# A change to a kernel

A Trainium2 kernel in raw Bass. Each change is traced through the code before it is run; then its result is given, and at the end why.

## The inputs

The reference program's inputs, by name, type and shape:

~~~text
x: float32 [6250, 256]
src: int32 [100000]
dst: int32 [100000]
edge_weight: float32 [100000]
L0_gnn_eps: float32 [1]
L0_gnn_W1: float32 [256, 256]
L0_gnn_b1: float32 [256]
L0_gnn_g1: float32 [256]
L0_gnn_be1: float32 [256]
L0_gnn_W2: float32 [256, 256]
L0_gnn_b2: float32 [256]
L0_gnn_g2: float32 [256]
L0_gnn_be2: float32 [256]
L0_ffn_Wr: float32 [256, 8]
L0_ffn_br: float32 [8]
L0_ffn_ln_g: float32 [8, 256]
L0_ffn_ln_b: float32 [8, 256]
L0_ffn_W1: float32 [8, 256, 1024]
L0_ffn_b1: float32 [8, 1024]
L0_ffn_W2: float32 [8, 1024, 256]
L0_ffn_b2: float32 [8, 256]
L1_gnn_c1_w1: float32 [256, 256]
L1_gnn_c1_b1: float32 [256]
L1_gnn_c1_w2: float32 [256, 256]
L1_gnn_c1_b2: float32 [256]
L1_gnn_c1_g: float32 [256]
L1_gnn_c1_b: float32 [256]
L1_gnn_bn1_g: float32 [256]
L1_gnn_bn1_b: float32 [256]
L1_gnn_c2_w1: float32 [256, 256]
L1_gnn_c2_b1: float32 [256]
L1_gnn_c2_w2: float32 [256, 256]
L1_gnn_c2_b2: float32 [256]
L1_gnn_c2_g: float32 [256]
L1_gnn_c2_b: float32 [256]
L1_gnn_bn2_g: float32 [256]
L1_gnn_bn2_b: float32 [256]
L1_ffn_sW1: float32 [256, 256]
L1_ffn_sb1: float32 [256]
L1_ffn_sW2: float32 [256, 128]
L1_ffn_sb2: float32 [128]
L1_ffn_sW3: float32 [128, 256]
L1_ffn_sb3: float32 [256]
L1_ffn_eW1: float32 [4, 256, 128]
L1_ffn_eb1: float32 [4, 128]
L1_ffn_eW2: float32 [4, 128, 64]
L1_ffn_eb2: float32 [4, 64]
L1_ffn_eW3: float32 [4, 64, 256]
L1_ffn_eb3: float32 [4, 256]
L1_ffn_gW: float32 [256, 4]
L1_ffn_gb: float32 [4]
~~~

## The kernel

This version passes the check below. Parts that the changes do not touch are left out, as marked.

~~~python
from contextlib import ExitStack
import numpy as np
import concourse.bass as bass
from concourse import mybir
F32 = mybir.dt.float32
I32 = mybir.dt.int32
I16 = mybir.dt.int16
BF16 = mybir.dt.bfloat16
ALU = mybir.AluOpType
ACT = mybir.ActivationFunctionType
AX = mybir.AxisListType
P = 128
# ... lines 13 to 15 left out
NB = 50
# ... lines 17 to 22 left out
SRC, DST, WEIGHT = range(3)
# ... lines 24 to 58 left out
KC = NA * G
STREAMS = ((0, 2), (1, 4), (4, 6))
CUTS = (0, NEAR, NEAR + HALF, NA)
NEAR_LOOPS, FAR_LOOPS = NEAR // 2, HALF
TOP = max(t0 + w for t0, w in STREAMS)
# ... lines 64 to 66 left out
ZW = 800
# ... lines 68 to 103 left out
def pair_rows(c, s):
    t0, w = STREAMS[s]
    return c.pair_dram[s][0:NB * P * w, :].rearrange("(p n) d -> p (n d)", p=P)
# ... lines 107 to 118 left out
def add_pairs(pool, c, f, n, r, k, before):
# ... lines 120 to 128 left out
    pool.indirect_dma_start(c.pair_dram[1 + s], bass.IndirectOffsetOnAxis(ap=goal[:, j:j + 1], axis=0),
# ... lines 130 to 139 left out
def prepare(nc, c, a):
    def run(block, sb, sem):
# ... lines 142 to 166 left out
        def _(sp):
# ... lines 168 to 180 left out
            sp.dma_start(c.eps[:], a["L0_gnn_eps"][None, :].to_broadcast([P, 1])).then_inc(c.eps_in, 16)
# ... lines 182 to 193 left out
        def _(act):
            act.wait_ge(zero_made, 1)
            act.copy(c.zeros, zero[:, 0:1].to_broadcast([P, ZERO])).then_inc(blank, 1)
            act.wait_ge(blank, 1)
            act.wait_ge(c.x_in[1], 16 * (X_PART // 4))
            for k in range(1, COPIES):
                act.dma_start(c.sum_dram[k].rearrange("(p n r) d -> p n (r d)", p=P, r=ZERO // D),
                              c.zeros[:, None, :].to_broadcast([P, SUM_ROWS * D // P // ZERO, ZERO])).then_inc(c.blanked[k], 16)
            act.dma_start(c.sum_dram[0][NB * P:SUM_ROWS, :], c.zeros[:, 0:D]).then_inc(c.blanked[0], 16)
        @block.gpsimd
        def _(pool):
# ... lines 205 to 222 left out
            pool.memset(high[:], float(P * STREAMS[0][1] - 1)).then_inc(bounds_set, 1)
            pool.wait_ge(bounds_set, 2)
            ends = [(t0 * P, (t0 + w) * P - 1) for t0, w in STREAMS[1:]] + [(-1, N)]
# ... lines 226 to 251 left out
        def _(dve):
# ... lines 253 to 267 left out
            keys = turned[DST].rearrange("r (h e) -> r h e", h=2)
            dve.tensor_reduce(range_f[:, :, 0], keys, AX.X, ALU.min).then_inc(v, 1)
            dve.tensor_reduce(range_f[:, :, 1], keys, AX.X, ALU.max).then_inc(v, 1)
# ... lines 271 to 282 left out
            for h in range(2):
                tt(range_rows[:, 0:NG * 2].rearrange("k (h r w) -> k h r w", h=2, w=2)[:, h],
                   range_f[:, h, None, :].to_broadcast([GR, GR, 2]), c.ident[0:GR, 0:GR, None].to_broadcast([GR, GR, 2]), ALU.mult).then_inc(v, 1)
# ... lines 286 to 323 left out
def load_lane(eng, c, g, h):
    eng.dma_start(lanes_of(c, h), c.src_dram[bass.ds(g * GE, GE)][None, :].to_broadcast([P, GE])).then_inc(c.lane_in[h], 16)
def scattered_sum(nc, c, a):
# ... lines 327 to 329 left out
    def run(block, sb, sem):
# ... lines 331 to 366 left out
        keys, local, weight, other_key = [af[:, at + i * KC:at + (i + 1) * KC] for i in range(4)]
# ... lines 368 to 378 left out
        blank_rows = af[:, at:at + ZW]
        assert at + ZW <= PROW
# ... lines 381 to 385 left out
        keys_set, keys_turned, keys_copied, half_made, key_out, rows_blank = (
            sem(n) for n in ("keys_set", "keys_turned", "keys_copied", "half_made", "key_out", "rows_blank"))
# ... lines 388 to 391 left out
        DW = STREAMS[0][1]
# ... lines 393 to 397 left out
        DENSE_STEPS = 5
        DENSE_FROM = NJ - NJ // DENSE_STEPS
        assert DW * P == D and NJ % DENSE_STEPS == 0 and DENSE_FROM > NEAR_LOOPS + 1
        near_ready, near_free, far_out = ([sem(f"{n}{r}") for r in range(2)] for n in ("near_ready", "near_free", "far_out"))
        near_added, near_clear, near_blanked = sem("near_added"), sem("near_clear"), sem("near_blanked")
# ... lines 403 to 411 left out
                return LOOPS * UN + h
            at = nc.s_assert_within(first + i, 0, LOOPS - (h > 0), skip_runtime_bounds_check_because=ROUNDS_OR_NONE)
            return at * UN + h
        def tiles_of(eng, g, n):
            _, ends = nc.values_load_multi_w_load_instructions(
                c.dst_ranges[0:1, bass.ds(g * 2, n * 2)], engines=[eng], min_val=0, max_val=FULL + 1,
                skip_runtime_bounds_check_because=CLAMPED)
            return [(nc.s_assert_within(ends[2 * u], 0, FULL, skip_runtime_bounds_check_because=CLAMPED), ends[2 * u + 1])
                    for u in range(n)]
        def within(b):
            return nc.s_assert_within(b, 0, FULL, skip_runtime_bounds_check_because=CLAMPED)
        def in_order(eng, first, ahead_of, now, after=lambda n: None, beside=lambda i, h, side: None, ranges=None):
            def tiles(i, n=UN):
                return tiles_of(ranges, group_at(first, i, 1) - 1, n)
            def step(i, h, ends):
                nxt = ends[h + 1] if h + 1 < len(ends) else None
                ahead_of(i + (h + 1) // UN, (h + 1) % UN, nxt)
                now(i, h, ends[h])
            left = loops_left(eng)
            ends = tiles(0, UN + 1)
            ahead_of(0, 0, ends[0])
            for h in range(UN):
                step(0, h, ends)
                after(h + 1)
                beside(0, h, "keys")
            for lo, hi, side in ((1, NEAR_LOOPS + 1, "both"), (NEAR_LOOPS + 1, DENSE_FROM, "far"), (DENSE_FROM, NJ, "dense")):
                with eng.Fori(lo, hi) as i:
                    ends = tiles(i, UN + 1)
                    for h in range(UN):
                        step(i, h, ends)
                        beside(i, h, side)
            with eng.Fori(NJ, left) as i:
                ends = tiles(i, UN + 1)
                for h in range(UN):
                    step(i, h, ends)
            ends = tiles_of(ranges, LOOPS * UN, TAIL)
            for h in range(TAIL):
                if h + 1 < TAIL:
                    ahead_of(left, h + 1, ends[h + 1], LOOPS * UN + h + 1)
                now(left, h, ends[h], LOOPS * UN + h)
        def side_groups(i, side):
            near = [(0, r, (i - 1) * 2 + r, r * 3) for r in range(2)]
            far = [(1, r, (i - 1) * 2 + (NEAR + r), 1 + r * 3) for r in range(2)]
            return {"both": near + far, "far": far, "dense": far, "keys": []}[side]
        assert FAR_LOOPS == NJ - 1 and NEAR == 2 * NEAR_LOOPS and HALF == FAR_LOOPS and 2 * FAR_LOOPS == NA - NEAR
        @block.sync
        def _(sp):
            first = first_loop(sp)
            def lane(i, h):
                take(sp, lane_free[h % LR])
                load_lane(sp, c, group_at(first, i, h), h)
            for h in range(LR):
                load_lane(sp, c, first * UN + h, h)
            load_w(sp, c, 0, a["L0_gnn_W1"])
            load_w(sp, c, 1, a["L0_gnn_W2"])
            sp.dma_start(c.router_w[:], a["L0_ffn_Wr"].rearrange("(k p) n -> p k n", p=P)).then_inc(c.router_in, 16)
            sp.dma_start(c.router_b[:], a["L0_ffn_br"][None, :].to_broadcast([P, E8])).then_inc(c.router_in, 16)
            def key_lane(r, g):
                take(sp, key_lane_free[r])
                sp.dma_start(key_lanes[r], c.key_dram[bass.ds(g * GE, GE)][None, :].to_broadcast([P, GE])).then_inc(key_lane_in[r], 16)
            def blank_pairs(i, s, per, n):
                sp.dma_start(pair_rows(c, s)[:, bass.ds((i * per + n) * ZW, ZW)], blank_rows).then_inc(pairs_blanked, 16)
            def both(i, blank=None, start=0):
                for h in range(start, UN):
                    lane(i, h)
                    if h == 1:
                        key_lane(0, (i - 1) * 2)
                    if h == 2:
                        key_lane(1, (i - 1) * 2 + NEAR)
                    if h == 4:
                        key_lane(0, (i - 1) * 2 + 1)
                    if h == 5:
                        key_lane(1, (i - 1) * 2 + (NEAR + 1))
                    if blank is not None and h < 5:
                        s = 1 + h % 2 if h < 4 else 2
                        blank_pairs(blank, s, 1 + s, h // 2)
            def load_matrix(i, h):
                b, r = (i - DENSE_FROM) * DENSE_STEPS + h, h % 2
                take(sp, matrix_free[r])
                sp.dma_start(matrix[r], pair_rows(c, 0)[:, bass.ds(b * 2 * D, 2 * D)]).then_inc(matrix_in[r], 16)
# ... lines 492 to 503 stand in the diff
                lane(1, h)
            sp.wait_ge(half_made, 1)
# ... lines 506 to 515 stand in the diff
                if s:
                    sp.dma_start(c.pair_dram[s][NB * P * w:, :], blank_rows[:, 0:P]).then_inc(pairs_blanked, 16)
            both(1, start=LR)
            BLANKS = NB * P // (2 * ZW) * 4
            assert BLANKS == 16 and 2 + BLANKS == NEAR_LOOPS and [w for t0, w in STREAMS[1:]] == [4, 6]
            with sp.Fori(2, NEAR_LOOPS) as i:
                both(i, blank=i - 2)
            both(NEAR_LOOPS)
            with sp.Fori(NEAR_LOOPS + 1, DENSE_FROM) as i:
                far(i)
            sp.wait_ge(near_added, 16 * NEAR * G)
            sp.wait_ge(begun[2], 16)
            with sp.Fori(DENSE_FROM, NJ) as i:
                far(i, dense=True)
            left = loops_left(sp)
            with sp.Fori(NJ, left) as i:
                for h in range(UN):
                    lane(i, h)
            for h in range(TAIL):
                lane(None, h)
            sp.wait_ge(cols, 1)
            for lo, w, at in ((0, KD, 0), (KD * E8, KD, KD), (2 * KD * E8, KH, 2 * KD)):
                sp.dma_start(c.expert_dram[:, :, at:at + w].rearrange("e p w -> p e w"),
                             c.pcol[:, P + lo:P + lo + E8 * w].rearrange("p (e w) -> p e w", w=w)).then_inc(record_out, 16)
            sp.wait_ge(record_out, 48)
            sp.wait_ge(pairs_blanked, 16 * (2 + 5 * BLANKS))
        @block.gpsimd
        def _(pool):
            def first_adds(h):
                take(pool, msg_ready[h % LR])
                for j in range(G):
                    at, n = h * G + j, h * G + j - COPIES
                    before = [w for w in range(at) if homes[w] == homes[at]]
                    if before:
                        pool.wait_ge(added[before[-1]], 16)
                    else:
                        pool.wait_ge(c.blanked[homes[at]], 16)
                    if n >= 0 and n not in before:
                        pool.wait_ge(added[n], 16)
                    if homes[at] == 0 and not before:
                        for w in begun:
                            pool.wait_ge(w, 16)
                    pool.sem_inc(msg_free[n // G % LR], 1)
                    pool.indirect_dma_start(c.sum_dram[homes[at]],
                                            bass.IndirectOffsetOnAxis(ap=idx[:, h % LR, j:j + 1], axis=0),
                                            msg[:, h % LR * G + j, :], None, compute_op=ALU.add).then_inc(added[at], 16)
            def near_add(i, n):
                r, j = n // G % 2, n % G
                done = (i - 1) * (2 * G) + n
                if j == 0:
                    take(pool, near_ready[r])
                if not isinstance(done, int) or done:
                    pool.wait_ge(near_added, done * 16)
                    pool.sem_inc(near_clear, 1)
                    if j == 0:
                        pool.sem_inc(near_free[1 - r], 1)
                if isinstance(done, int) and done == 0:
                    pool.wait_ge(near_blanked, 32)
                goals = near_rec[r][:, j // 2, 2 * P:REC].bitcast(I32)
                pool.indirect_dma_start(c.pair_dram[0], bass.IndirectOffsetOnAxis(ap=goals[:, j % 2:j % 2 + 1], axis=0),
                                        near_rec[r][:, j // 2, j % 2 * P:(j % 2 + 1) * P], None, compute_op=ALU.add).then_inc(near_added, 16)
            def add_rows(i, h, near=()):
                take(pool, msg_ready[h % LR])
                for j in range(G):
                    at, n = h * G + j, h * G + j - COPIES
                    if n >= 0:
                        pool.wait_ge(added[n], i * 16 + 16)
                    else:
                        pool.wait_ge(added[n + NS], i * 16)
                    pool.sem_inc(msg_free[n // G % LR], 1)
                    pool.indirect_dma_start(c.sum_dram[at % COPIES],
                                            bass.IndirectOffsetOnAxis(ap=idx[:, h % LR, j:j + 1], axis=0),
                                            msg[:, h % LR * G + j, :], None, compute_op=ALU.add).then_inc(added[at], 16)
                    if at % 3 == 2 and at // 3 in near:
                        near_add(i, at // 3 - 2)
            pool.wait_ge(grown_ready, 1)
            tiles, rows = first_rows[1]
            for t in tiles:
                ins = pool.tensor_scalar(rows[:, (t - tiles[0]) * D:(t - tiles[0] + 1) * D], c.X[:, t, :], grown[:, t:t + 1], None, ALU.mult)
            chain(pool, ins, spread)
# ... lines 596 to 606 left out
            with pool.Fori(NEAR_LOOPS + 2, left) as i:
                for h in range(UN):
                    add_rows(i, h)
            for h in range(TAIL):
                add_rows(left, h)
            pool.wait_ge(near_added, 16 * NEAR * G)
            for n in range(NS):
                pool.wait_ge(added[n], left * 16 + 16 * (n < TAIL * G))
        @block.scalar
        def _(act):
            def scale_mix(b, s):
                take(act, mixed[s])
                take(act, coef_free[s])
                chain(act, act.activation(coef[s], mix[s][:], ACT.Copy, scale=c.rstd[:, bass.ds(b, 1)]), small)
                act.sem_inc(coef_ready[s], 1)
                act.sem_inc(pick_free[s], 1)
                act.sem_inc(mix_free[s], 1)
            def ahead_of(i, h, ends, g=None):
                scale_mix(ends[0], h % 2)
            def now(i, h, ends, g=None):
                s, r = h % 2, h % LR
                lo, hi = ends
                with act.If(lo + 1 < hi):
                    with act.Fori(lo + 1, hi) as b:
                        scale_mix(within(b), 2)
                take(act, msg_free[r], G)
                take(act, goal_ready[r])
                act.copy(idx[:, r, :], goal[:, r, :])
                take(act, fetched[s])
                for q in range(2):
                    ins = act.activation(msg[:, r * G + q * 2:r * G + q * 2 + 2, :].rearrange("p j d -> p (j d)"), out[s][q][:], ACT.Copy)
                chain(act, ins, small)
                act.sem_inc(out_free[s], 1)
                act.sem_inc(same_free[r], 1)
                act.sem_inc(msg_ready[r], 1)
            def x_beside(i, h):
                if h == 0:
                    act.copy(x_rows[:], c.X[:, bass.ds(i * 2, 2), :]).then_inc(x_rows_ready, 1)
                if h == 2:
                    take(act, x_turned)
                    act.copy(x_cols[:], seven[:].rearrange("p (a n) -> p a n", n=P)).then_inc(x_cols_ready, 1)
                if h == 5:
                    take(act, x_summed)
                    act.copy(c.x_router[:, bass.ds(i * 2, 2), :], seven[:, 0:2 * E8].rearrange("p (t e) -> p t e", e=E8)).then_inc(x_read, 1)
            def side_beside(i, h, side):
                for kind, r, g, at in side_groups(i, side):
                    if at != h - 1:
                        continue
                    rec, b = (near_rec, far_rec)[kind][r], kind * 2 + r
                    take(act, side_mixed)
                    if kind:
                        take(act, far_out[r], 16)
                    else:
                        take(act, near_free[r])
                    act.copy(rec[:, :, 2 * P:REC].bitcast(I32), goal_key[:, b, :].rearrange("p (h j) -> p h j", h=2))
                    chain(act, act.copy(rec[:, :, 0:2 * P], mix[2][:].rearrange("p (h w) -> p h w", h=2)), small)
                    act.sem_inc(mix_free[2], 1)
                    act.sem_inc(key_free[kind], 1)
                    act.sem_inc(goal_free[b], 1)
                    if kind:
                        act.dma_start(c.rec_dram[bass.ds(g - NEAR, 1)].rearrange("a h p w -> p (a h) w"), rec).then_inc(far_out[r], 16)
                    else:
                        act.sem_inc(near_ready[r], 1)
            def dense_beside(i, h):
                if h > 0:
                    b, r = (i - DENSE_FROM) * DENSE_STEPS + (h - 1), (h - 1) % 2
                    take(act, multiplied)
                    take(act, product_out[r], 16)
                    chain(act, act.copy(product[r], mix[2][:]), small)
                    act.sem_inc(mix_free[2], 1)
                    act.dma_start(c.near_dram[0:NB * P, :].rearrange("(p t) d -> p (t d)", t=NB)[:, bass.ds(b * 2 * D, 2 * D)], product[r]
                                  ).then_inc(product_out[r], 16)
                if h < DENSE_STEPS:
                    take(act, flipped)
                    for d in range(DW):
                        ins = act.activation(upright[h % 2][:, d * BLK:(d + 1) * BLK], mix[2][:, d * BLK:(d + 1) * BLK], ACT.Copy,
                                             scale=c.rstd[:, d:d + 1])
                    chain(act, ins, small)
                    act.sem_inc(mix_free[2], 1)
                    act.sem_inc(matrix_free[h % 2], 1)
# ... lines 687 to 700 stand in the diff
                    ins = act.activation(rows[:, (t - tiles[0]) * D:(t - tiles[0] + 1) * D], c.X[:, t, :], ACT.Copy, scale=grown[:, t:t + 1])
                chain(act, ins, small)
                act.dma_start(sums_at(tiles), rows[:, 0:len(tiles) * D]).then_inc(begun[n], 16)
            act.wait_ge(mean_ready[0], 1)
            centre(act, early)
            act.wait_ge(mean_ready[1], 1)
            centre(act, late_act)
            root(act, go, done, c.rstd)
            for s in range(3):
                act.sem_inc(coef_free[s], 1)
            for r in range(LR - 1):
                act.sem_inc(msg_free[r], G)
            if COPIES < G:
                act.sem_inc(msg_free[LR - 1], G - COPIES)
            take(act, scaled)
            act.wait_ge(centred, NB)
            act.wait_ge(grown_ready, 1)
            first_sum(2)
            for r in range(2):
                act.sem_inc(far_out[r], 16)
                act.sem_inc(near_free[r], 1)
                act.sem_inc(product_out[r], 16)
                act.sem_inc(matrix_free[r], 1)
            def first_ready():
                tiles, rows = first_rows[0]
                take(act, rows_scaled)
                act.dma_start(sums_at(tiles), rows[:, 0:len(tiles) * D]).then_inc(begun[0], 16)
            def fourth_sum():
                for k in range(COPIES):
                    act.wait_ge(c.blanked[k], 16)
                first_sum(3)
            in_order(act, first_loop(act), ahead_of, now, lambda n: (first_ready(), fourth_sum()) if n == 1 else None, beside=beside, ranges=mybir.EngineType.Activation)
            act.wait_ge(x_read, 1)
            for r in range(2):
                take(act, far_out[r], 16)
                take(act, product_out[r], 16)
        @block.tensor
        def _(pe):
            def mix_picks(h, s):
                take(pe, pick_ready[s])
                take(pe, mix_free[s])
                for j in range(G):
                    mm = pe.matmul(mix[s][:, j * P:(j + 1) * P], picks[s][:, j, :], same[h % LR][:, j, :], start=True, stop=True)
                mm.then_inc(mixed[s], 1)
            def rows_of(b, s, p, first):
                take(pe, coef_ready[p])
                for j in range(G):
                    mm = pe.matmul(out[s][j // 2][:, j % 2 * D:(j % 2 + 1) * D], coef[p][:, j * P:(j + 1) * P], tile_at(c.X, b),
                                   start=(first and j % 2 == 0), stop=True, skip_group_check=True)
                mm.then_inc(coef_free[p], 1)
            def ahead_of(i, h, ends, g=None):
                mix_picks(h, h % 2)
            def now(i, h, ends, g=None):
                s = h % 2
                lo, hi = ends
                take(pe, out_free[s])
                rows_of(lo, s, s, True)
                with pe.If(lo + 1 < hi):
                    with pe.Fori(lo + 1, hi) as b:
                        mix_picks(h, 2)
                        rows_of(within(b), s, 2, False)
                pe.matmul(out[s][1][0:32, 2 * D - 1:2 * D], c.blank[:], c.blank[:, 0:1], start=False, stop=True,
                          skip_group_check=True).then_inc(fetched[s], 1)
            pe.wait_ge(c.par_in, 16 * len(c.pat))
            for w in range(2):
                pe.transpose(c.ps[7][:, w * P:w * P + P], c.prow[:, w, :], c.ident[:]).then_inc(par_turned, 1)
            def x_beside(i, h):
                if h == 1:
                    take(pe, x_rows_ready)
                    take(pe, x_read)
                    for q in range(2):
                        for k in range(KD):
                            mm = pe.transpose(seven[:, (q * KD + k) * P:(q * KD + k + 1) * P], x_rows[:, q, k * P:(k + 1) * P], c.ident[:])
                    mm.then_inc(x_turned, 1)
                if h == 4:
                    take(pe, x_cols_ready)
                    pe.wait_ge(c.router_in, 32)
                    for q in range(2):
                        for k in range(KD):
                            mm = pe.matmul(seven[:, q * E8:(q + 1) * E8], x_cols[:, q * KD + k, :], c.router_w[:, k, :],
                                           start=(k == 0), stop=(k == KD - 1))
                    mm.then_inc(x_summed, 1)
            def side_beside(i, h, side):
                for kind, r, g, at in side_groups(i, side):
                    if at != h - 1:
                        continue
                    take(pe, side_ready[kind])
                    take(pe, mix_free[2])
                    for j in range(G):
                        mm = pe.matmul(mix[2][:, j * P:(j + 1) * P], same_key[kind][:, j, :], key_picks[kind][:, j, :], start=True, stop=True)
                    mm.then_inc(side_mixed, 1)
            def dense_beside(h):
                if h > 0:
                    r = (h - 1) % 2
                    take(pe, upright_ready[r])
                    take(pe, mix_free[2])
                    for q in range(2):
                        for d in range(DW):
                            mm = pe.matmul(mix[2][:, q * D:(q + 1) * D], upright[r][:, d * BLK + q * P:d * BLK + (q + 1) * P], c.X[:, d, :],
                                           start=(q == 0 and d == 0), stop=True, skip_group_check=True)
                    mm.then_inc(multiplied, 1)
                if h < DENSE_STEPS:
                    r = h % 2
                    take(pe, matrix_in[r], 16)
                    take(pe, mix_free[2])
                    for q in range(2):
                        for d in range(DW):
                            mm = pe.transpose(mix[2][:, d * BLK + q * P:d * BLK + (q + 1) * P], matrix[r][:, (q * DW + d) * P:(q * DW + d + 1) * P], c.ident[:])
# ... lines 809 to 817 stand in the diff
                    for b in range(3):
                        mm = pe.transpose(mix[2][0:KT, b * P:(b + 1) * P], keys[:, b * KT:(b + 1) * KT], c.ident[:])
                    mm.then_inc(keys_turned, 1)
            pe.wait_ge(cols, 1)
            pe.wait_ge(centred, NB)
            in_order(pe, first_loop(pe), ahead_of, now, beside=beside, ranges=mybir.EngineType.PE)
        @block.vector
        def _(dve):
            tt, ts = dve.tensor_tensor, dve.tensor_scalar
            first = first_loop(dve)
            def lane_firsts(i, h, g):
                r = h % LR
                lane = lanes_of(c, h)
                dve.wait_ge(c.lane_in[h], i * 16 + 16)
                take(dve, same_free[r])
                for j in range(G):
                    ins = dve.scalar_tensor_tensor(same[r][:, j, :], lane[:, j * P:(j + 1) * P], c.edges[:, SRC, bass.ds(g * G + j, 1)],
                                                   c.not_after[:], ALU.is_equal, ALU.mult, accum_out=seen[:, j:j + 1])
                chain(dve, ins, v)
                dve.sem_inc(lane_free[r], 1)
                chain(dve, dve.scalar_tensor_tensor(moved[:], seen[:], 1.5, c.other[:, bass.ds(g * G, G)], ALU.is_gt, ALU.mult), v)
                tt(goal[:, r, :], moved[:], c.row_of[:, bass.ds(g * G, G)], ALU.add).then_inc(goal_ready[r], 1)
            def pick(g, s, key):
                for j in range(G):
                    ins = ts(picks[s][:, j, :], c.iota[:], key(j), c.edges[:, WEIGHT, bass.ds(g * G + j, 1)], ALU.is_equal, ALU.mult)
                ins.then_inc(pick_ready[s], 1)
            def ahead_of(i, h, ends, g=None):
                g = group_at(first, i, h) if g is None else g
                lane_firsts(i, h, g)
                take(dve, pick_free[h % 2])
                pick(g, h % 2, lambda j: c.edges[:, DST, bass.ds(g * G + j, 1)])
            def now(i, h, ends, g=None):
                g = group_at(first, i, h) if g is None else g
                lo, hi = ends
                with dve.If(lo + 1 < hi):
                    with dve.Fori(lo + 1, hi) as b:
                        skip = nc.s_assert_within(b - lo, 1, FULL, skip_runtime_bounds_check_because=CLAMPED)
                        take(dve, pick_free[2])
                        chain(dve, ts(rest[:], c.edges[:, DST, bass.ds(g * G, G)], c.first[:, bass.ds(skip, 1)], None, ALU.subtract), v)
                        pick(g, 2, lambda j: rest[:, j:j + 1])
            def columns(t, s):
                return t[:, CUTS[s] * G:CUTS[s + 1] * G]
            def keys_first():
                firsts = c.dst_ranges[:, 0:2 * NA].rearrange("p (g w) -> p g w", w=2)[:, :, 0]
                by_group = lambda t: t.rearrange("p (g t) -> p g t", t=G)
                chain(dve, dve.tensor_copy(first_tile[:], firsts), v)
                chain(dve, dve.scalar_tensor_tensor(by_group(absolute), bcast(first_tile[:], G), float(P), by_group(c.edges[:, DST, 0:KC]),
                                                    ALU.mult, ALU.add), v)
                chain(dve, dve.tensor_copy(tile_i[:], absolute), v)
                chain(dve, ts(tile_i[:], tile_i[:], P.bit_length() - 1, None, ALU.logical_shift_right), v)
                chain(dve, dve.tensor_copy(tile_f[:], tile_i[:]), v)
            def keys_second():
                for s, (t0, w) in enumerate(STREAMS):
                    ts(columns(tile_f, s), columns(tile_f, s), float(t0), float(t0 + w - 1), ALU.max, ALU.min).then_inc(v, 1)
                    ts(spare_key[:, s:s + 1], c.node[:, 0:1], float(NB * P * w - MID), None, ALU.add).then_inc(v, 1)
                take(dve, v, 6)
                chain(dve, dve.scalar_tensor_tensor(local, tile_f[:], -float(P), absolute, ALU.mult, ALU.add), v)
                for s, (t0, w) in enumerate(STREAMS):
                    ts(columns(tile_f, s), columns(tile_f, s), -float(t0 + MID), None, ALU.add).then_inc(v, 1)
                take(dve, v, 3)
                for s, (t0, w) in enumerate(STREAMS):
                    dve.scalar_tensor_tensor(columns(keys, s), columns(c.row_of, s), float(w), columns(tile_f, s), ALU.mult, ALU.add).then_inc(v, 1)
                take(dve, v, 3)
                for s in range(3):
                    ts(columns(other_key, s), columns(keys, s), -1.0, spare_key[:, s:s + 1], ALU.mult, ALU.add).then_inc(v, 1)
                ts(weight, c.edges[:, WEIGHT, 0:KC], c.inside[:, 0:1], None, ALU.mult).then_inc(v, 1)
                take(dve, v, 4)
                dve.sem_inc(keys_set, 1)
            def keys_third():
                take(dve, keys_copied)
                dve.tensor_copy(key_half[0:KT], key_turned[0:KT, :].rearrange("c (b p) -> c b p", b=3)).then_inc(half_made, 1)
                for b in begun:
                    dve.wait_ge(b, 16)
                dve.memset(blank_rows, 0.0).then_inc(rows_blank, 1)
            def side_prepare(kind, r, g):
                b = kind * 2 + r
                take(dve, key_lane_in[kind], 16)
                take(dve, key_free[kind])
                for j in range(G):
                    ins = dve.scalar_tensor_tensor(same_key[kind][:, j, :], key_lanes[kind][:, j * P:(j + 1) * P], keys[:, bass.ds(g * G + j, 1)],
# ... lines 898 to 902 left out
                dve.scalar_tensor_tensor(goal_key[:, b, :], moved_key[:], float(MID), keys[:, bass.ds(g * G, G)], ALU.add, ALU.add)
# ... lines 904 to 907 left out
            def beside(i, h, side):
                for kind, r, g, at in side_groups(i, side):
                    if at == h:
                        side_prepare(kind, r, g)
                if side == "keys" and h == 1:
                    keys_first()
                if side == "keys" and h == 2:
                    keys_second()
                if side == "keys" and h == 5:
# ... lines 917 to 995 left out
def segment_sum(nc, c, edges, take_from, add_to, ranges, next_slot, next_w):
    def run(block, sb, sem):
# ... lines 998 to 1004 left out
        WA = [w * P for t0, w in STREAMS]
# ... lines 1006 to 1025 left out
        def _(sp):
            def step(t, d):
# ... lines 1028 to 1030 left out
                for s in range(len(STREAMS)):
                    sp.dma_start(step_rows[d][:, at:at + WA[s]], pair_rows(c, s)[:, bass.ds(t * WA[s], WA[s])]).then_inc(step_in[d], 16)
# ... lines 1033 to 1077 left out
        def _(pe):
# ... lines 1079 to 1104 left out
            assert STREAMS == ((0, 2), (1, 4), (4, 6)) and 1 <= LEFT <= RING and PER % DS == 0
# ... lines 1106 to 1120 left out
        def _(dve):
            def matrices(h, skip, s):
                cols = c.iota[:][:, None, :].to_broadcast([P, G, P])
                keys = edge[:, h, add_to, :][:, :, None].to_broadcast([P, G, P])
                if skip is None:
                    ins = dve.tensor_tensor(hot[:, s], cols, keys, ALU.is_equal)
                else:
                    ins = dve.scalar_tensor_tensor(hot[:, s], cols, c.first[:, bass.ds(skip, 1)], keys, ALU.add, ALU.is_equal)
# ... lines 1129 to 1541 left out
def message_rows(nc, c, w, w_ready, b_dram, from_x):
    def run(block, sb, sem):
# ... lines 1544 to 1553 left out
        def _(sp):
            sp.dma_start(bias[:], b_dram[None, :].to_broadcast([P, D])).then_inc(w_in, 16)
# ... lines 1556 to 1624 left out
def bcast(ap, n):
    return ap[:, :, None].to_broadcast([ap.shape[0], ap.shape[1], n])
def token_rows(c):
    return c.x_dram[SPARE:SPARE + TOKEN_ROWS, :].rearrange("(p t) d -> p (t d)", t=NB)
def router(nc, c):
    HB, HR = 5, 3
    XC = 10
    def run(block, sb, sem):
# ... lines 1633 to 1714 left out
        def _(dve):
# ... lines 1716 to 1724 left out
            chain(dve, tt(logit, bcast(old_mean[:], ne), c.ps[0][:, None, 0:ne].to_broadcast([P, NB, ne]), ALU.mult), v)
            chain(dve, tt(logit, logit, c.x_router[:], ALU.add), v)
            chain(dve, tt(logit, logit, bcast(c.rstd[:], ne), ALU.mult), v)
            chain(dve, tt(logit, logit, c.router_b[:, None, :].to_broadcast([P, NB, ne]), ALU.add), v)
# ... lines 1729 to 1783 left out
            chain(dve, tt(pos, pos, base[:, None, :].to_broadcast([P, NB, E8]), ALU.add), v)
# ... lines 1785 to 1801 left out
            for q in range(n2 // HB):
# ... lines 1803 to 1805 left out
                tt(hot_slot[r], c.iota[:][:, None, :].to_broadcast([P, HB, P]), bcast(both(lane)[:, at], P), ALU.is_equal)
# ... lines 1807 to 1824 left out
def expert_ffn(nc, c, a):
# ... lines 1826 to 1829 left out
    def run(block, sb, sem):
# ... lines 1831 to 1843 left out
        turn, ph, py = c.ps[0], c.ps[1:1 + HB], c.ps[1 + HB:3 + HB]
# ... lines 1845 to 1855 left out
        def _(sp):
            def load(i, s, wait):
# ... lines 1858 to 1868 left out
                sp.dma_start(b2[s], one(a["L0_ffn_b2"]).to_broadcast([P, D])).then_inc(slot_in[s], 16)
# ... lines 1870 to 2030 left out
def combine_message(nc, c, w, w_ready, b_dram):
    PARTS = ((0, 6), (6, 16), (16, 26), (26, 38), (38, 50))
    def run(block, sb, sem):
# ... lines 2034 to 2051 left out
        def _(sp):
            for n, (lo, hi) in enumerate(PARTS):
                sp.dma_start(flat(c.X)[:, lo * D:hi * D], token_rows(c)[:, lo * D:hi * D]).then_inc(rows_in[n], 16)
                if n == 1:
                    sp.dma_start(bias[:], b_dram[None, :].to_broadcast([P, D])).then_inc(b_in, 16)
# ... lines 2057 to 2147 left out
        def _(dve):
# ... lines 2149 to 2152 left out
            def windows_first():
# ... lines 2154 to 2161 left out
                for h in range(2):
                    dve.tensor_tensor(window_rows.rearrange("k (h r w) -> k h r w", h=2, w=2)[:, h],
                                      count_f[:, h, None, :].to_broadcast([GR, GR, 2]),
                                      c.ident[0:GR, 0:GR, None].to_broadcast([GR, GR, 2]), ALU.mult).then_inc(v, 1)
# ... lines 2166 to 2212 left out
def last_rows_and_mlp(nc, c, a, out_dram):
    ne, W = EN, 2 * max(hi - lo for lo, hi in TAIL_PARTS)
    def run(block, sb, sem):
# ... lines 2216 to 2250 left out
        def _(sp):
            sp.dma_start(wr[:], a["L1_ffn_gW"].rearrange("(k p) n -> p k n", p=P)).then_inc(w_in, 16)
            sp.dma_start(br[:], a["L1_ffn_gb"][None, :].to_broadcast([P, ne])).then_inc(w_in, 16)
            for view, source in loads:
                sp.dma_start(view, source).then_inc(mlp_in, 16)
            for e in range(EN):
                sp.dma_start(bias3[e], a["L1_ffn_eb3"][e:e + 1, :].to_broadcast([P, D])).then_inc(bias_in, 16)
            sp.dma_start(bias3[EN], a["L1_ffn_sb3"][None, :].to_broadcast([P, D])).then_inc(bias_in, 16)
# ... lines 2259 to 2300 left out
        def _(act):
# ... lines 2302 to 2344 left out
            def spread_gates(j):
# ... lines 2346 to 2348 left out
                act.copy(gate_rows.rearrange("p q (e h) -> p q e h", h=EH2),
                         c.gate[:, j * 2:j * 2 + 2, 0:ne][:, :, :, None].to_broadcast([P, 2, ne, EH2])).then_inc(gate_spread, 1)
# ... lines 2351 to 2505 left out
        def _(dve):
# ... lines 2507 to 2521 left out
            def step(kind, b):
                if kind == "list":
                    take(dve, list_turned)
                    chain(dve, tt(logit[:, b * 2:b * 2 + 2, :], list_at(b).rearrange("p (t e) -> p t e", e=ne),
                                  br[:][:, None, :].to_broadcast([P, 2, ne]), ALU.add), v_dve)
# ... lines 2527 to 2603 left out
            chain(dve, tt(logit[:, 0:2 * head, :], up[1][:, 0:2 * head * ne].rearrange("p (t e) -> p t e", e=ne),
                          br[:][:, None, :].to_broadcast([P, 2 * head, ne]), ALU.add), v_dve)
# ... lines 2606 to 2632 left out
def build(nc, a, out_dram):
# ... lines 2634 to 2655 left out
    c.pair_dram = [nc.dram_tensor(f"pair_sums{s}", (NB * P * w + P, P), F32).ap() for s, (t0, w) in enumerate(STREAMS)]
# ... lines 2657 to 2717 left out
~~~

## The check

Each version is built for the chip and then run in the instruction-level simulator with its race detector on. The run must end, and the outputs must be finite and agree with the reference within bounds. A version can fail by a data race, a semaphore race, a deadlock, NaN or inf, wrong values, a read of memory that it has not written, or a refusal by the build. The simulator fills memory that was never written with NaN and refuses most reads of bytes that still belong to an earlier tile.

## Change 1, to the kernel above

~~~diff
--- before.py
+++ after.py
@@ -492,12 +492,14 @@
             def far(i, dense=False):
                 for h in range(UN):
                     lane(i, h)
-                    if dense and h < DENSE_STEPS:
-                        load_matrix(i, h)
                     if h == 2:
                         key_lane(1, (i - 1) * 2 + NEAR)
                     if h == 5:
                         key_lane(1, (i - 1) * 2 + (NEAR + 1))
+                    if dense and h >= 2:
+                        load_matrix(i, h - 2)
+                if dense:
+                    load_matrix(i, DENSE_STEPS - 1)
             for h in range(LR, UN):
                 lane(0, h)
             for h in range(LR):
@@ -506,10 +508,6 @@
             sp.dma_start(c.key_dram.rearrange("(b c p) -> c b p", b=3, c=KT), key_half[0:KT]).then_inc(key_out, 16)
             sp.wait_ge(key_out, 16)
             sp.wait_ge(rows_blank, 1)
-            near_rows = NB * P * STREAMS[0][1]
-            sp.dma_start(pair_rows(c, 0).rearrange("p (n r) -> p n r", r=ZW),
-                         blank_rows[:, None, :].to_broadcast([P, near_rows // ZW, ZW])).then_inc(near_blanked, 16)
-            sp.dma_start(c.pair_dram[0][near_rows:, :], blank_rows[:, 0:P]).then_inc(near_blanked, 16)
             key_lane(0, 0)
             key_lane(1, NEAR)
             for s, (t0, w) in enumerate(STREAMS):
@@ -687,14 +685,20 @@
                     act.sem_inc(upright_ready[h % 2], 1)
             def beside(i, h, side):
                 x_beside(i, h)
-                side_beside(i, h, side)
                 if side == "dense":
                     dense_beside(i, h)
+                side_beside(i, h, side)
                 if side == "keys" and h == 3:
                     take(act, keys_turned)
                     chain(act, act.copy(key_turned[0:KT, :], mix[2][0:KT, 0:3 * P]), small)
                     act.sem_inc(mix_free[2], 1)
                     act.sem_inc(keys_copied, 1)
+                if side == "keys" and h == 5:
+                    near_rows = NB * P * STREAMS[0][1]
+                    act.wait_ge(rows_blank, 1)
+                    act.dma_start(pair_rows(c, 0).rearrange("p (n r) -> p n r", r=ZW),
+                                  blank_rows[:, None, :].to_broadcast([P, near_rows // ZW, ZW])).then_inc(near_blanked, 16)
+                    act.dma_start(c.pair_dram[0][near_rows:, :], blank_rows[:, 0:P]).then_inc(near_blanked, 16)
             def first_sum(n):
                 tiles, rows = first_rows[n]
                 for t in tiles:
@@ -809,9 +813,9 @@
                     mm.then_inc(flipped, 1)
             def beside(i, h, side):
                 x_beside(i, h)
-                side_beside(i, h, side)
                 if side == "dense":
                     dense_beside(h)
+                side_beside(i, h, side)
                 if side == "keys" and h == 3:
                     take(pe, keys_set)
                     take(pe, mix_free[2])
~~~

### Trace

1. The diff, in order.
 - sync `far`: `load_matrix(i, h)` moves from beside lane h to `load_matrix(i, h - 2)` for h >= 2, plus `load_matrix(i, DENSE_STEPS - 1)` after the loop. It touches `matrix[0/1]`, `matrix_free`, `matrix_in`, and the order against `key_lane(1, ..)`.
 - sync: the two DMAs that blank `pair_dram[0]` (`near_blanked`, 32 in all) go away.
 - scalar `beside`: `dense_beside` now comes before `side_beside`. At keys, h == 5, scalar waits for `rows_blank` and issues the two blanking DMAs.
 - tensor `beside`: the same swap. PSUM `mix[2]` and `mix_free[2]` are involved.

2. Sizes. `assert BLANKS == 16 and 2 + BLANKS == NEAR_LOOPS` gives NEAR_LOOPS = 18 and NEAR = 36. `pair_rows(c, 0)` has 50*2*128 = 12800 columns; with D = 256, a matrix load takes 512, so 25 loads. DENSE_FROM > 19, NJ divisible by 5 and 25 loads agree with NJ = 25, DENSE_FROM = 20. FAR_LOOPS = 24 = HALF, NA = 84, KC = 336, KT = 112, consistent. The last group event is at = 4, handled at h = 5, and `dense_beside` handles h - 1 up to 4, so UN = 6.

3. Does the shifted load still cover each matrix once? In loop 20, h = 2, 3, 4, 5 gives loads 0, 1, 2, 3, then load 4 after the loop: b = 0..4. Loop 22 gives 10..14 and loop 24 gives 20..24. Slots run 0,1,0,1,0 per loop. The tensor engine takes `matrix_in[h % 2]` for h = 0..4, also 0,1,0,1,0. Counts and slots agree across the seam: each loop ends on slot 0 and starts on slot 0 on both sides.

4. Can a slot be overwritten while it is read? `take(sp, matrix_free[r])` precedes each load, and scalar increments it only after `take(act, flipped)`, which follows the last transpose reading `matrix[r]`. Each slot begins with one credit, so at most one DMA per `matrix_in[r]` is in flight, and the 16 awaited belongs to that DMA alone. The partial-count trouble that the Trainium skill's DMA page describes for two in-flight DMAs on one semaphore does not arise.

5. Could the later position starve the tensor engine? Load (i,0) now sits behind `lane(i, 2)` and `key_lane(1, (i-1)*2+NEAR)`. The lane needs a vector release LR lanes back; LR's value is not printed. For LR = 3 that is group (i-1,5), done in vector step (i-1,4); for LR = 2 it is (i,0), done in step (i-1,5). Neither needs tensor beside (i,0). The key lane needs `key_lane_free[1]` from the preparation at (i-1, 4), also earlier.
 Load (i,1) is behind `lane(i,3)`, needing at most vector group (i,1), prepared in step (i,0). Load (i,2) needs `matrix_free[0]` from scalar (i,0), and is consumed at tensor (i,2).
 Load (i,3) is behind `lane(i,5)` and the second key lane. That needs the vector preparation at=1 of loop i, whose `key_free[1]` came from scalar at h = 5 of the loop before. It needs scalar (i,1) and serves tensor (i,3). Load (i,4) needs scalar (i,2) and serves tensor (i,4).

6. Does a blocked load starve lanes? `lane(i,5)` is wanted by vector step (i,4) and sits behind load (i,2), which needs scalar (i,0). `lane(i+1,0)` is wanted in step (i,5), behind load (i,4), needing scalar (i,2). Every edge points to earlier work, so no cycle forms.

7. The swap. Does `mix[2]` keep one order on both engines? Tensor at h = 2 in loop 20: product of step 1 (`multiplied`), transposes of step 2 (`flipped`), then the far group at = 1 (`side_mixed`), each behind `take(pe, mix_free[2])`. Scalar: `take(act, multiplied)`, `take(act, flipped)`, `take(act, side_mixed)`, each releasing `mix_free[2]` after its read chain. Same order. At h = 0 there is only the transpose; at h = 5 the product of 4, then far at = 4. `upright_ready[(h-1)%2]` was raised by scalar at h - 1. The vector engine prepares far at h = 1 and 4, one step before use, and waits on nothing reordered within that step in the printed lines.

8. PSUM flags after the swap: the product sets `start` only at q = 0, d = 0. The PSUM page says that this clears the bits of the whole bank, so the q = 1 half overwrites at d = 0 and adds at d = 1, whatever wrote before it. Side matmuls each start and stop alone, and clearing bits leaves data. The new predecessor in the bank does no harm, and the single credit keeps scalar reads apart from tensor writes.

9. The moved blanking. Who writes `blank_rows` first? `dve.memset(blank_rows, 0.0).then_inc(rows_blank, 1)`; scalar waits for 1 before either DMA. Sync still has its own `wait_ge(rows_blank, 1)` for streams 1 and 2. Both waits are plain and only one increment exists, so neither consumes the other's. The local `near_rows` is defined again on scalar; its printed sync uses went with the removed block. The geometry is [128, 16, 800] over 12800 columns, plus the 128 spare rows.

10. Can scalar wait for ever at keys h = 5? `keys_third` needs `keys_copied` (scalar, h == 3) and all `begun`. `begun[0]`, `begun[3]` are issued by scalar at `n == 1`, `begun[2]` before `in_order`. `begun[1]` belongs to pool rows whose DMA line is left out; `first_adds` waits on all of `begun`, so that issue must precede it. The call of `keys_third` under `h == 5` is left out too, but loop 1's first key lane depends on `half_made`, so it must run by then. Vector's `ahead_of(1, 0)` needs `pick_free[0]`, raised by scalar in step (0,3), and an earlier `same_free`. No edge leads back to scalar after this wait.

11. Is pool's first add into `pair_dram[0]` still after the zeros? `done == 0` keeps `pool.wait_ge(near_blanked, 32)`; two DMAs of 16 make 32 only when both have fully landed. Later adds chain on `near_added`. Sync's `wait_ge(near_added, 16 * NEAR * G)` precedes the matrix loads, so it inherits the order. That same pool wait also retires the read of `blank_rows` before the block's memory is reused. Queue order is not relied on, as the DMA page requires.

12. Weighing: the riskiest new access is scalar's DMA zeroing `pair_dram[0]` against pool's accumulates. It is closed by `pool.wait_ge(near_blanked, 32)` after, and `act.wait_ge(rows_blank, 1)` before. The swaps match on both engines and the five loads match five takes. The forecast is a pass, with residual risk in the omitted vector and pool lines.

Verdict before the run: it passes the check (chance of passing: 88 in 100).

### Result

The version passed the check. It also gave the right result on a Trainium2 chip.

## Why change 1 passed

A near version deadlocked:

~~~text
DeadlockException: Deadlock detected!
simulate(): machine quiescent with 5 timeline(s) still parked — deadlock:
  Core 0: DVE waits for SP, SP waits for DVE.
  The program has branches, so an instruction said to be still to come may never run.
  Core 0: DVE is stuck at I-9558 (EventSemaphore, just before kernel.py:901): scattered_sum321_key_lane_in1 (Sem212) is 0 and must be >= 16. SP I-861 (DMACopy, kernel.py:471) would add 16, but comes 35 instructions after I-737, where SP is stuck.
[cut]
~~~

From that version to this one:

~~~diff
--- before.py
+++ after.py
@@ -493,12 +493,12 @@
                 for h in range(UN):
                     lane(i, h)
+                    if h == 2:
+                        key_lane(1, (i - 1) * 2 + NEAR)
+                    if h == 5:
+                        key_lane(1, (i - 1) * 2 + (NEAR + 1))
                     if dense and h >= 2:
                         load_matrix(i, h - 2)
                 if dense:
                     load_matrix(i, DENSE_STEPS - 1)
-                    if h == 2:
-                        key_lane(1, (i - 1) * 2 + NEAR)
-                    if h == 5:
-                        key_lane(1, (i - 1) * 2 + (NEAR + 1))
             for h in range(LR, UN):
                 lane(0, h)
~~~

The easiest place to break was sync's `far`, where key-lane loads share a queue with the matrix loads that change 1 moves later. `key_lane(1, (i - 1) * 2 + NEAR)` at `h == 2` and `key_lane(1, (i - 1) * 2 + (NEAR + 1))` at `h == 5` stay inside `for h in range(UN)`, outside `if dense`. Every far loop, 19 to 24, therefore loads both lanes that vector's preparations at 1 and 4 take.

The near version put both conditions after the loop, under `if dense:`. Loop 19 is not dense and issued neither. In the dense loops `h` is left at 5, so only the second call is built there.

The message fits: DVE waits for `key_lane_in1`, which is 0 and must be 16, and the SP DMA that would add 16 comes 35 instructions after the place where SP is stuck. Likely DVE stands at the first far preparation of loop 19, and SP at the `lane_free` take of `lane(20, 0)`, whose release vector gives only in a later step. The message does not name SP's wait.

The rule comes from the code: one `key_lane_in[1]` load for each `side_prepare(1, ...)`, issued ahead of any sync wait that needs vector to pass that preparation. The moved matrix loads keep this, needing only scalar steps already reachable. Zeroing stays ordered by `act.wait_ge(rows_blank, 1)` and `pool.wait_ge(near_blanked, 32)`.

The trace in hindsight. The forecast was right. Steps 5 and 6 decided it, following the sync queue through lanes, key lanes and loads. Step 5 leaves LR open, but `both(1, start=LR)` with the early `key_lane(0, 0)` and `key_lane(1, NEAR)` excludes its LR = 2 case. It traced dense loops only and did not count the key lanes of loop 19, the place where the near version fails. Step 10 rested on left-out lines: pool's `begun[1]` DMA and the `keys_third` call. Step 7 spoke only for the printed vector lines. The passing run settles those doubts for the order run in the simulator, and the chip gave the right result.

To carry over. When prefetches are moved within an in-order issuing loop, count each consumer's load in every mode of the loop, the non-dense trip included. Then check that each load precedes any wait on the same queue that needs its consumer to advance, and that conditions on the loop index stay inside the loop.
